# Fetching most of the expert routing weights through DRAM row broadcasts, instead of spreading them over the partitions on the tensor engine

A Trainium2 kernel in raw Bass, reviewed for correctness before it was run.

## The reference

~~~python
import numpy as np
import jax
import jax.numpy as jnp
def _softmax(x, axis=-1):
    return jax.nn.softmax(x, axis=axis)
def _gelu(x):
    return jax.nn.gelu(x, approximate=True)
def _silu(x):
    return jax.nn.silu(x)
def _sigmoid(x):
    return jax.nn.sigmoid(x)
def _layernorm(x, axis=-1, eps=1e-05):
    m = jnp.mean(x, axis=axis, keepdims=True)
    v = jnp.var(x, axis=axis, keepdims=True)
    return (x - m) / jnp.sqrt(v + eps)
def _scatter_add(tgt, idx, src, axis=0):
    return tgt.at[idx].add(src)
def _segment_sum(src, seg, n):
    return jax.ops.segment_sum(src, seg, n)
kernel_name = 'mk_vit_tower_d1_tok_img256_r4_03af98'
def setup_inputs(seed: int=0):
    np.random.seed(seed)
    _w = jnp.asarray
    def _rec_inputs():
        import jax
        import jax.numpy as jnp
        _rk = jax.random.key(seed)
        x = 7.22013e-05 + 1.00017 * jax.random.normal(jax.random.fold_in(_rk, 1), (4, 1, 1024, 64), jnp.float32)
        return x
    x = _rec_inputs()
    def _L0_tok_setup():
        import jax, jax.numpy as jnp
        import numpy as np
        T, D_IN, D_INT, D_OUT, B = (1024, 64, 64, 64, 8)
        key = jax.random.key(seed)
        ks = jax.random.split(key, 12)
        s_in = 1.0 / np.sqrt(D_IN)
        s_int = 1.0 / np.sqrt(D_INT)
        return {'x_batched': jax.random.normal(ks[0], (B, 1, T, D_IN), dtype=jnp.float32), 'd_gamma_batched': jax.random.uniform(ks[1], (T, T), dtype=jnp.float32), 'Wq': jax.random.uniform(ks[2], (D_IN, D_INT), jnp.float32, -s_in, s_in), 'bq': jax.random.uniform(ks[3], (D_INT,), jnp.float32, -s_in, s_in), 'Wk': jax.random.uniform(ks[4], (D_IN, D_INT), jnp.float32, -s_in, s_in), 'bk': jax.random.uniform(ks[5], (D_INT,), jnp.float32, -s_in, s_in), 'Wv': jax.random.uniform(ks[6], (D_IN, D_INT), jnp.float32, -s_in, s_in), 'bv': jax.random.uniform(ks[7], (D_INT,), jnp.float32, -s_in, s_in), 'Wo': jax.random.uniform(ks[8], (D_INT, D_OUT), jnp.float32, -s_int, s_int), 'bo': jax.random.uniform(ks[9], (D_OUT,), jnp.float32, -s_int, s_int), 'prelu_a': jnp.float32(0.25)}
    _L0_tok_all = _L0_tok_setup()
    _L0_tok_in = {k: v for k, v in _L0_tok_all.items() if k in ('d_gamma_batched', 'Wq', 'bq', 'Wk', 'bk', 'Wv', 'bv', 'Wo', 'bo', 'prelu_a')}
    del _L0_tok_all
    def _L0_attn_setup():
        import jax, jax.numpy as jnp
        import numpy as np
        B, N, C, H = (1024, 64, 64, 8)
        key = jax.random.key(seed)
        ks = jax.random.split(key, 6)
        return {'x': jax.random.normal(ks[0], (B, N, C), dtype=jnp.float32), 'qkv_w': jax.random.normal(ks[1], (C, 3 * C), dtype=jnp.float32) * 0.02, 'qkv_b': jax.random.normal(ks[2], (3 * C,), dtype=jnp.float32) * 0.02, 'proj_w': jax.random.normal(ks[3], (C, C), dtype=jnp.float32) * 0.02, 'proj_b': jax.random.normal(ks[4], (C,), dtype=jnp.float32) * 0.02, 'rpb_table': jax.random.normal(ks[5], (2 * N - 1, H), dtype=jnp.float32) * 0.02}
    _L0_attn_all = _L0_attn_setup()
    _L0_attn_in = {k: v for k, v in _L0_attn_all.items() if k in ('qkv_w', 'qkv_b', 'proj_w', 'proj_b', 'rpb_table')}
    del _L0_attn_all
    def _L0_ffn_setup():
        import jax, jax.numpy as jnp
        import numpy as np
        E = 8
        K = 2
        D = 64
        H = 128
        DOUT = 64
        EPS = 1e-05
        key = jax.random.key(seed)
        ks = jax.random.split(key, 9)
        s = 0.02
        return {'x': jax.random.normal(ks[0], (4, 2048, D), jnp.float32), 'gamma': 1.0 + 0.05 * jax.random.normal(ks[1], (D,), jnp.float32), 'beta': 0.05 * jax.random.normal(ks[2], (D,), jnp.float32), 'Wr': 0.01 * jax.random.normal(ks[3], (D, E), jnp.float32), 'br': jnp.zeros((E,), jnp.float32), 'W1': s * jax.random.normal(ks[4], (E, D, H), jnp.float32), 'b1': s * jax.random.normal(ks[5], (E, H), jnp.float32), 'W2': s * jax.random.normal(ks[6], (E, H, DOUT), jnp.float32), 'b2': s * jax.random.normal(ks[7], (E, DOUT), jnp.float32)}
    _L0_ffn_all = _L0_ffn_setup()
    _L0_ffn_in = {k: v for k, v in _L0_ffn_all.items() if k in ('gamma', 'beta', 'Wr', 'br', 'W1', 'b1', 'W2', 'b2')}
    del _L0_ffn_all
    return {'x': x, 'L0_tok_d_gamma_batched': _L0_tok_in['d_gamma_batched'], 'L0_tok_Wq': _L0_tok_in['Wq'], 'L0_tok_bq': _L0_tok_in['bq'], 'L0_tok_Wk': _L0_tok_in['Wk'], 'L0_tok_bk': _L0_tok_in['bk'], 'L0_tok_Wv': _L0_tok_in['Wv'], 'L0_tok_bv': _L0_tok_in['bv'], 'L0_tok_Wo': _L0_tok_in['Wo'], 'L0_tok_bo': _L0_tok_in['bo'], 'L0_tok_prelu_a': _L0_tok_in['prelu_a'], 'L0_attn_qkv_w': _L0_attn_in['qkv_w'], 'L0_attn_qkv_b': _L0_attn_in['qkv_b'], 'L0_attn_proj_w': _L0_attn_in['proj_w'], 'L0_attn_proj_b': _L0_attn_in['proj_b'], 'L0_attn_rpb_table': _L0_attn_in['rpb_table'], 'L0_ffn_gamma': _L0_ffn_in['gamma'], 'L0_ffn_beta': _L0_ffn_in['beta'], 'L0_ffn_Wr': _L0_ffn_in['Wr'], 'L0_ffn_br': _L0_ffn_in['br'], 'L0_ffn_W1': _L0_ffn_in['W1'], 'L0_ffn_b1': _L0_ffn_in['b1'], 'L0_ffn_W2': _L0_ffn_in['W2'], 'L0_ffn_b2': _L0_ffn_in['b2']}
def reference(x, L0_tok_d_gamma_batched, L0_tok_Wq, L0_tok_bq, L0_tok_Wk, L0_tok_bk, L0_tok_Wv, L0_tok_bv, L0_tok_Wo, L0_tok_bo, L0_tok_prelu_a, L0_attn_qkv_w, L0_attn_qkv_b, L0_attn_proj_w, L0_attn_proj_b, L0_attn_rpb_table, L0_ffn_gamma, L0_ffn_beta, L0_ffn_Wr, L0_ffn_br, L0_ffn_W1, L0_ffn_b1, L0_ffn_W2, L0_ffn_b2):
    import jax
    import jax.numpy as jnp
    def _L0_tok_ref(x_batched, d_gamma_batched, Wq, bq, Wk, bk, Wv, bv, Wo, bo, prelu_a):
        import jax, jax.numpy as jnp
        import numpy as np
        T, D_IN, D_INT, D_OUT, B = (1024, 64, 64, 64, 8)
        x = x_batched.reshape(x_batched.shape[0], T, D_IN)
        q = x @ Wq + bq
        k = x @ Wk + bk
        v = x @ Wv + bv
        scores = jnp.einsum('btd,bsd->bts', q, k)
        retained = jnp.einsum('bts,bsd->btd', d_gamma_batched * scores, v)
        y = retained @ Wo + bo
        out = jnp.where(y >= 0, y, prelu_a * y)
        return out
    def _L0_attn_ref(x, qkv_w, qkv_b, proj_w, proj_b, rpb_table):
        import jax, jax.numpy as jnp
        import numpy as np
        B, N, C, H = (1024, 64, 64, 8)
        Bw, Nw, Cd = x.shape
        nh = rpb_table.shape[1]
        dh = Cd // nh
        scale = dh ** (-0.5)
        qkv = (x @ qkv_w + qkv_b).reshape(Bw, Nw, 3, nh, dh)
        q, k, v = (qkv[:, :, 0], qkv[:, :, 1], qkv[:, :, 2])
        attn = jnp.einsum('bnhd,bmhd->bhnm', q * scale, k)
        coords = jnp.arange(Nw)
        rel_idx = coords[:, None] - coords[None, :] + (Nw - 1)
        bias = jnp.transpose(rpb_table[rel_idx], (2, 0, 1))
        attn = jax.nn.softmax(attn + bias[None], axis=-1)
        out = jnp.einsum('bhnm,bmhd->bnhd', attn, v).reshape(Bw, Nw, Cd)
        return out @ proj_w + proj_b
    def _L0_ffn_ref(x, gamma, beta, Wr, br, W1, b1, W2, b2):
        import jax, jax.numpy as jnp
        import numpy as np
        E = 8
        K = 2
        D = 64
        H = 128
        DOUT = 64
        EPS = 1e-05
        mu = jnp.mean(x, axis=-1, keepdims=True)
        var = jnp.mean(jnp.square(x - mu), axis=-1, keepdims=True)
        xn = (x - mu) * jax.lax.rsqrt(var + EPS) * gamma + beta
        logits = jnp.einsum('bsd,de->bse', xn, Wr) + br
        top_vals, top_idx = jax.lax.top_k(logits, K)
        w = jax.nn.softmax(top_vals, axis=-1)
        w_full = jnp.einsum('bsk,bske->bse', w, jax.nn.one_hot(top_idx, E, dtype=w.dtype))
        y = jnp.zeros(x.shape[:-1] + (DOUT,), x.dtype)
        for e in range(E):
            h = jax.nn.gelu(jnp.einsum('bsd,dh->bsh', xn, W1[e]) + b1[e], approximate=False)
            y_e = jnp.einsum('bsh,hd->bsd', h, W2[e]) + b2[e]
            y = y + y_e * w_full[..., e, None]
        return y
    h = _L0_tok_ref(x, L0_tok_d_gamma_batched, L0_tok_Wq, L0_tok_bq, L0_tok_Wk, L0_tok_bk, L0_tok_Wv, L0_tok_bv, L0_tok_Wo, L0_tok_bo, L0_tok_prelu_a)
    h = h + _L0_attn_ref(_layernorm(h, axis=-1), L0_attn_qkv_w, L0_attn_qkv_b, L0_attn_proj_w, L0_attn_proj_b, L0_attn_rpb_table)
    h = h + _L0_ffn_ref(_layernorm(h, axis=-1), L0_ffn_gamma, L0_ffn_beta, L0_ffn_Wr, L0_ffn_br, L0_ffn_W1, L0_ffn_b1, L0_ffn_W2, L0_ffn_b2)
    return h
_drawn_inputs = setup_inputs
def setup_inputs(seed=0):
    import zlib
    import numpy as np
    out = dict(_drawn_inputs(seed))
    spreads = {'L0_ffn_br': (0.0, 0.8)}
    factors = {'L0_tok_bo': 34.095,
     'L0_attn_qkv_w': 25.08,
     'L0_attn_qkv_b': 64.0,
     'L0_attn_proj_w': 23.877,
     'L0_attn_proj_b': 64.0,
     'L0_attn_rpb_table': 200.0,
     'L0_ffn_gamma': 8.0,
     'L0_ffn_beta': 21.542,
     'L0_ffn_Wr': 8.0,
     'L0_ffn_W1': 8.0,
     'L0_ffn_b1': 64.0,
     'L0_ffn_W2': 8.0,
     'L0_ffn_b2': 64.0}
    for name, (base, spread) in spreads.items():
        noise = np.random.default_rng([zlib.crc32(name.encode()), seed]).standard_normal(out[name].shape)
        drawn = base * np.exp(spread * noise) if base else spread * noise
        out[name] = jnp.asarray(drawn.astype(out[name].dtype))
    for name, factor in factors.items():
        out[name] = (out[name] * factor).astype(out[name].dtype)
    return out
~~~

## The kernel before

This version passed the check below.

Parts that the change does not touch are left out, as marked.

~~~python
import math
import numpy as np
import concourse.bass as bass
from concourse import mybir
from contextlib import ExitStack
def vit_tower_kernel(nc, x_t, gamma_t, tok_pack, aug_pack, up_pack, wide_pack, b2_rows, rpb_rev, out):
    fp32 = mybir.dt.float32
    bf16 = mybir.dt.bfloat16
    ALU = mybir.AluOpType
    ACT = mybir.ActivationFunctionType
    AX = mybir.AxisListType.X
    P = 128
    D, N_ALL = x_t.shape
    T = gamma_t.shape[0]
    B = N_ALL // T
    NT = T // P
    HALF = T // 2
    NH, RPB = rpb_rev.shape
    DH = D // NH
    G = B * NH
    PARTS = 3
    E = b2_rows.shape[0] // PARTS
    HID = wide_pack.shape[0]
    TERMS = 6
    ROWS = TERMS * DH
    UPPER = P // 2
    MAXROWS = ROWS + PARTS
    RING = 4
    VC = 32
    FW = 2 * P
    CH = 512
    NCH = N_ALL // CH
    WARM = (5, 2, 2)
    EPS = 1e-5
    SCALE = float(DH) ** -0.5
    LOWEST = -3.0e38
    UNITS = B * E
    PHASES = (slice(0, 1), slice(1, B - 1), slice(B - 1, B))
    TILES = tuple(slice(p.start * NT, p.stop * NT) for p in PHASES)
    ds = bass.ds
    qk_scratch = nc.dram_tensor("qk_parts", [2, G, DH, TERMS, T], bf16).ap()
    v_scratch = nc.dram_tensor("v_padded", [G, P, NT * VC], fp32).ap()
    o_scratch = nc.dram_tensor("outputs", [G, VC, T], fp32).ap()
    r_scratch = nc.dram_tensor("inverse_sums", [G, T], fp32).ap()
    m_scratch = nc.dram_tensor("maxima", [2, P * VC], bf16).ap()
    f_scratch = nc.dram_tensor("bias_parts", [G, PARTS, FW], bf16).ap()
    out_v = out.rearrange("(n p) d -> p n d", p=P)
    ctx = ExitStack()
    with ctx:
        def sb(name, shape, dt):
            return ctx.enter_context(nc.sbuf_tensor(name, shape, dt))
        def sem(name):
            return ctx.enter_context(nc.semaphore(name))
        gamma_sb = sb("gamma_sb", [P, NT, T], fp32)
        x_rows = sb("x_rows", [P, N_ALL], fp32)
        tok_w = sb("tok_w", [P, tok_pack.shape[1]], fp32)
        DC = D + 1
        wq_t, wk_t, wv_t = (tok_w[:, DC * i:DC * i + D] for i in range(3))
        bq_c, bk_c, bv_c = (tok_w[:, DC * i + D:DC * (i + 1)] for i in range(3))
        wo_s = tok_w[0:D, 3 * DC:3 * DC + D]
        w_fold = sb("w_fold", [P, P + 2 * DC + 1], fp32)
        wkq_d, wvo, vo_b, kq_b = (w_fold[:, a:z] for a, z in ((0, P), (P, P + DC), (P + DC, P + 2 * DC),
                                                              (P + 2 * DC, P + 2 * DC + 1)))
        bv_b = sb("bv_b", [D, 2, P], fp32)
        qkv_w = sb("qkv_w", [P, 3 * D], fp32)
# ... lines 66 to 68 left out
        UPS = E * HID
# ... lines 70 to 99 left out
        v_s = sb("v_s", [P, 2, NT, DC], fp32)
        gated = sb("gated", [P, 2, T], fp32)
        ret_t = sb("ret_t", [P, HALF], fp32)
        y_s = sb("y_s", [P, NT, D], fp32)
        neg_s = sb("neg_s", [P, NT, D], fp32)
# ... lines 105 to 112 left out
        rstd = sb("rstd", [P, 2, NT], fp32)
        hn_t = sb("hn_t", [P, HALF], fp32)
        qk_h = sb("qk_h", [P, T], bf16)
        qk_rest = sb("qk_rest", [P, T], fp32)
        qk_m = sb("qk_m", [P, T], bf16)
        qk_l = sb("qk_l", [P, T], bf16)
        v_pad = sb("v_pad", [P, NH, NT, VC], fp32)
        q_ring = sb("q_ring", [P, RING, T], bf16)
        k_ring = sb("k_ring", [P, RING, T], bf16)
        x_ring = sb("x_ring", [P, RING, PARTS, P], bf16)
        v_ring = sb("v_ring", [P, RING, NT, VC], fp32)
        probs = sb("probs", [P, 4, T], fp32)
        nmax = sb("nmax", [P, 2, NT], fp32)
        max_rest = sb("max_rest", [P, 2, NT], fp32)
        SQ = VC
# ... lines 128 to 131 left out
        inverse = sb("inverse", [P, B, D], fp32)
        inv_all = x_rows[:, 0:B * HALF].rearrange("p (b q) -> p b q", b=B)
        ao_all = sb("ao_all", [P, B, HALF], fp32)
        xf = gamma_sb[:, 0:2, :].rearrange("p a t -> p (a t)").rearrange("p (b n) -> p b n", b=B)
        wt = gamma_sb[:, 3, :].bitcast(bf16).rearrange("p (b n) -> p b n", b=B)
        ye_t = gamma_sb[:, 4, 0:HALF]
        lg = sb("lg", [P, B * NT, E], fp32)
        lg2 = sb("lg2", [P, B * NT, E], fp32)
        eq = sb("eq", [P, B * NT, E], fp32)
        hot1 = sb("hot1", [P, B * NT, E], fp32)
        hot2 = sb("hot2", [P, B * NT, E], fp32)
        top1 = sb("top1", [P, B * NT], fp32)
        top2 = sb("top2", [P, B * NT], fp32)
        rk = sb("rk", [P, B * NT], fp32)
        gap = sb("gap", [P, B * NT], fp32)
        e_gap = sb("e_gap", [P, B * NT], fp32)
        den = sb("den", [P, B * NT], fp32)
        w_top1 = sb("w_top1", [P, B * NT], fp32)
        w_top2 = sb("w_top2", [P, B * NT], fp32)
        w_full = sb("w_full", [P, B * NT, E], fp32)
        w_rest = sb("w_rest", [P, B * NT, E], fp32)
        e_base = sb("e_base", [P, B * NT], fp32)
        w_p = sb("w_p", [P, B, NT // 2, 2, UPPER], bf16)
        hid = probs[:, 0:2, :]
        hid_w = probs[:, 2:4, :]
        out_s = (y_s, neg_s)
        ps = ctx.enter_context(nc.psum_tensor("ps", [P, 8, 512], fp32))
        tok_w_loaded = sem("tok_w_loaded")
        wide_loaded = sem("wide_loaded")
        small_loaded = sem("small_loaded")
        aug_loaded = sem("aug_loaded")
        x_loaded = [sem(f"x_loaded{b}") for b in range(B)]
        gamma_loaded = [sem(f"gamma_loaded{i}") for i in range(NT // 2)]
        pool_seq = sem("pool_seq")
        dve_seq = sem("dve_seq")
        act_seq = sem("act_seq")
        consts_ready = sem("consts_ready")
        ident_ready = sem("ident_ready")
        warm_ready = sem("warm_ready")
        bv_spread = sem("bv_spread")
        tables_ready = sem("tables_ready")
        pads_ready = sem("pads_ready")
# ... lines 174 to 239 left out
        lg_read = sem("lg_read")
        gap_ready = sem("gap_ready")
        e_gap_ready = sem("e_gap_ready")
        w_split = sem("w_split")
        w_turned = sem("w_turned")
        w_t_copied = sem("w_t_copied")
        up_done = sem("up_done")
        gelu_done = sem("gelu_done")
        spread_done = sem("spread_done")
        hid_scaled = sem("hid_scaled")
        down_done = sem("down_done")
        ye_copied = sem("ye_copied")
        ffn_done = sem("ffn_done")
        out_ready = sem("out_ready")
        route_seq = sem("route_seq")
        res_seq = sem("res_seq")
        norm_seq = sem("norm_seq")
        y_seq = sem("y_seq")
        out_stored = [sem(f"out_stored{i}") for i in range(2)]
        N_OPERANDS = 5
        N_MAX_ROWS = 16
        S1A, S2A, PVB = 0, 4, 7
        def key_bank(s, j):
            return S2A + (2 if j else s % 2)
        Q_TERMS = (slice(0, 3), slice(3, 6, 2), slice(4, 5))
        K_TERMS = (slice(2, 5), slice(0, 6, 5), slice(1, 2))
        def v_bank(b):
            return 5 if b else 2
        def turn_bank(n):
            return 7 if n == B - 1 else 5
        def up_bank(k):
            return 0 if k % 2 else 2
        block = ctx.enter_context(nc.Block())
        @block.sync
        def _(sp):
            def load_twice(to, of, done):
                for j in range(2):
                    sp.dma_start(to[D * j:D * (j + 1), :], of).then_inc(done, 16)
            def load_x(b):
                cols = slice(T * b, T * (b + 1))
                load_twice(x_rows[:, cols], x_t[:, cols], x_loaded[b])
            load_twice(tok_w, tok_pack, tok_w_loaded)
            load_x(0)
            gamma_v = gamma_t.rearrange("(s p) t -> p s t", p=P)
            for i in range(NT // 2):
                sp.dma_start(gamma_sb[:, 2 * i:2 * i + 2, :], gamma_v[:, 2 * i:2 * i + 2, :]
                             ).then_inc(gamma_loaded[i], 16)
            load_x(1)
            sp.dma_start(wide_w[:, :], wide_pack).then_inc(wide_loaded, 16)
            load_twice(qkv_w, aug_pack[0:D, :], aug_loaded)
            sp.dma_start(qkv_b[:, :], aug_pack[D:D + 1, :]).then_inc(aug_loaded, 16)
# ... lines 291 to 301 left out
            def load_operands(g, u):
                for j in range(2):
                    rows = slice(UPPER * j, UPPER * j + ROWS)
                    for qk, ring in ((1, k_ring), (0, q_ring)):
                        sp.dma_start(ring[rows, u, :],
# ... lines 307 to 309 left out
                sp.dma_start(x_ring[:, u, :, :],
                             bass.AP(tensor=f_g.tensor, offset=f_g.offset, ap=[[1, P], [FW, PARTS], [1, P]])
                             ).then_inc(operands[u], 16)
            def load_values(g, u):
                sp.dma_start(v_ring[:, u, :, :],
                             v_scratch[ds(g, 1), :, :].rearrange("o p n -> (o p) n")).then_inc(values_loaded[u], 16)
            def send_max_rows(turned, par, u, between):
# ... lines 317 to 321 left out
                for j in range(2):
                    sp.dma_start(q_ring[UPPER * j + ROWS:UPPER * j + MAXROWS, u, HALF * j:HALF * (j + 1)],
                                 m_scratch[par, PARTS * HALF * j:PARTS * HALF * (j + 1)].rearrange(
                                     "(i n) -> i n", i=PARTS)).then_inc(max_rows[par][j], 16)
            def store_output(copied, par, g, u):
# ... lines 327 to 340 left out
            def load_inverse(b):
                sp.wait_ge(inverse_stored[b // (B - 1)], 16 * (1 if b == B - 1 else B - 1))
                for j in range(2):
                    of = r_scratch[NH * b:NH * (b + 1), HALF * j:HALF * (j + 1)]
                    sp.dma_start(inv_all[D * j:D * (j + 1), b, :],
                                 of.rearrange("h (o q) -> h o q", o=1).to_broadcast([NH, DH, HALF])
                                 ).then_inc(ao_loaded[b // (B - 1)], 16)
            for b in range(B):
# ... lines 349 to 376 left out
            def attend_sp(it, first, last):
                for u in range(RING):
                    loads = not (first and u == 0) and not (last and u > 0)
                    if last and u == 0:
                        for i in range(2):
# ... lines 382 to 388 left out
                        sp.wait_ge(exp_done[1], (it * RING + u) * NT + 1)
                        load_operands(it * RING + (u - 1 + RING), (u - 1) % RING)
                    def outputs_and_values():
                        if not (first and u == 0):
                            store_output(it + (2 if u else 1), (u - 1) % 2, it * RING + (u - 1), (u - 1) % RING)
                        if loads:
                            load_values(it * RING + (u - 1 + RING), (u - 1) % RING)
                    if last and u == RING - 1:
                        outputs_and_values()
                    else:
                        send_max_rows(it * 2 + (u + 1) // 2, (u + 1) % 2, (u + 1) % RING, outputs_and_values)
                    if last and u == 0:
                        for b in range(B - 1):
                            store_inverse(b)
            attend_sp(0, True, False)
            with sp.Fori(1, G // RING - 1) as it:
                attend_sp(it, False, False)
            attend_sp(G // RING - 1, False, True)
            store_output(G // RING + 1, (RING - 1) % 2, G - 1, RING - 1)
            for i in range(2):
                sp.wait_ge(o_stored[i], 16 * G // 2 + 1)
            load_sums(B - 1)
            store_inverse(B - 1)
            load_inverse(B - 1)
            for b in range(B):
                halves = 2 if b == B - 1 else 1
                rows = NT // halves
                for i in range(halves):
                    sp.wait_ge(out_ready, b + 1 + i)
                    cols = slice(NT // 2 // halves * i, NT // 2 // halves * (i + 1))
                    for j in range(2):
                        first = NT * b + NT // 2 * j
                        sp.dma_start(out_v[:, first + cols.start:first + cols.stop, :],
                                     out_s[b % 2][:, NT // 2 * j + cols.start:NT // 2 * j + cols.stop, :]
                                     ).then_inc(out_stored[b % 2], 16)
            sp.wait_ge(out_stored[0], 16 * 2 * (B // 2))
            sp.wait_ge(out_stored[1], 16 * 2 * (B // 2 + 1))
        @block.gpsimd
        def _(pool):
            seq = [0]
            def after(ins):
                seq[0] += 1
                ins.then_inc(pool_seq, 1)
                pool.wait_ge(pool_seq, seq[0])
            gp = nc.gpsimd
            def ones_where(m, base, pattern, mult):
                return gp.affine_select(out=m, in_=m, compare_op=ALU.not_equal, fill=1.0, base=base,
                                        pattern=pattern, channel_multiplier=mult)
            after(gp.memset(ident[:, :], 0.0))
            ones_where(ident[:, :], 0, [[-1, P]], 1).then_inc(ident_ready, 1)
            for m, value in ((f_diff[:, :], 0.0), (b2_p[:, :, :, :], 0.0),
                             (k_ring[UPPER // 2:UPPER, :, :], 1.0), (k_ring[UPPER + UPPER // 2:P, :, :], 1.0)):
                after(gp.memset(m, value))
            after(gp.memset(v_pad[:, :, :, :], 0.0))
# ... lines 443 to 457 left out
            pool.wait_ge(ident_ready, 1)
            gp.tensor_scalar(proj_diag[:, :], ident[0:D, 0:D], proj_b[0:D, :], None, ALU.mult).then_inc(diag_ready, 1)
            pool.wait_ge(tables_ready, 1)
            def power(n):
# ... lines 462 to 497 left out
            def scale_attention(b):
                pool.wait_ge(ao_loaded[b // (B - 1)], 4 * 16 * (1 if b == B - 1 else B - 1))
                gp.tensor_tensor(ao_all[:, b, :], ao_all[:, b, :], inv_all[:, b, :], ALU.mult).then_inc(ao_scaled, 1)
            def square_late(b):
                n = B + b
                pool.wait_ge(xc_ready, n + 1)
                pool.wait_ge(var_ready, n)
                gp.tensor_tensor(sq[:, :, :], xc[:, n % 2, :, :], xc[:, n % 2, :, :], ALU.mult).then_inc(sq_ready, 1)
            def exp_gap(h):
                pool.wait_ge(gap_ready, h + 1)
# ... lines 508 to 521 left out
        def _(act):
            A = nc.scalar
# ... lines 524 to 621 left out
            def gelu(k):
                act.wait_ge(up_done, k + 1)
                if k >= 2:
                    act.wait_ge(hid_scaled, k - 1)
                bank, e = up_bank(k), k % E
                A.activation(hid[:, k % 2, :], ps[:, bank:bank + 2, :].rearrange("p a n -> p (a n)"),
# ... lines 628 to 637 left out
            def norm_copy(b):
                act.wait_ge(xn_turned, b + 1)
                A.activation(xf[:, b, :], ps[:, 7, :], ACT.Identity, scale=gam_c, bias=bet_c).then_inc(xf_ready, 1)
            def weights_copy(h):
                batches = PHASES[h]
                n = batches.stop - batches.start
# ... lines 644 to 646 left out
            WITHIN = {E - 1: (weights_copy, 1), E + 1: (leave_ye, 0), E + 4: (norm_copy, B - 1),
# ... lines 648 to 659 left out
        def _(dve):
            V = nc.vector
# ... lines 662 to 679 left out
            def bias_high():
                dve.wait_ge(aug_loaded, 3 * 16)
                V.tensor_scalar(qkv_w[:, 0:D], qkv_w[:, 0:D], SCALE, None, ALU.mult).then_inc(qk_scaled, 1)
                dve.wait_ge(small_loaded, 3 * 16)
                dve.wait_ge(pads_ready, 1)
# ... lines 685 to 706 left out
            def norm_var(n):
# ... lines 708 to 711 left out
                V.tensor_scalar(vare[:, par, :], var[:, par, :], 1.0 / D if n < B else (1.0 + EPS) / D,
                                EPS if n < B else EPS * EPS, ALU.mult, ALU.add).then_inc(vare_ready, 1)
            def norm_scale(n):
                par = n % 2
                dve.wait_ge(rstd_ready, n + 1)
                dve.wait_ge(xc_ready, n + 1)
                V.tensor_tensor(hn[:, par, :, :].rearrange("p (c j) d -> p j c d", j=2),
                                xc[:, par, :, :].rearrange("p (j c) d -> p j c d", j=2),
                                rstd[:, par, :].rearrange("p (j c o) -> p j c o", j=2, o=1
                                                          ).to_broadcast([P, 2, NT // 2, D]),
                                ALU.mult).then_inc(hn_ready, 1)
            def row_max(g, s, par):
                dve.wait_ge(s1_ready, g * NT + (s + 1))
                bank = S1A + 2 * (s % 2)
                V.tensor_reduce(nmax[:, par, s:s + 1], ps[:, bank:bank + 2, :].rearrange("p a n -> p (a n)"),
                                AX, ALU.max, negate=True).then_inc(s1_reduced[s % 2], 1)
            def turn_maxima(n, par, sent):
                dve.wait_ge(max_split, n + 1)
# ... lines 730 to 733 left out
            def gate(b, s):
# ... lines 735 to 741 left out
                V.scalar_tensor_tensor(out=gated[:, s % 2, :],
                                       in0=ps[:, 2 * (s % 2):2 * (s % 2) + 2, :].rearrange("p a n -> p (a n)"),
                                       scalar=v_s[:, b % 2, s, D:DC], in1=gamma_sb[:, s, :], op0=ALU.add,
                                       op1=ALU.mult).then_inc(tok_gated, 1)
            def leave_v(b):
                dve.wait_ge(v_projected, b + 1)
# ... lines 748 to 755 left out
            def activate(n):
# ... lines 757 to 764 left out
                dve.wait_ge(y_read, n + 1)
                V.tensor_scalar(neg_s[:, :, :], y_s[:, :, :], 0.0, alpha, ALU.min, ALU.mult).then_inc(y_seq, 1)
                dve.wait_ge(y_seq, n + 1)
                V.scalar_tensor_tensor(out=h_n, in0=y_s[:, :, :], scalar=0.0, in1=neg_s[:, :, :],
                                       op0=ALU.max, op1=ALU.add).then_inc(h_ready, 1)
            def first_center(n):
                dve.wait_ge(h_ready, n + 1)
# ... lines 772 to 825 left out
            first_maxima(8, 2 * NT)
            def invert_sums(b):
                dve.wait_ge(sums_loaded[b // (B - 1)], 16 * (1 if b == B - 1 else B - 1))
                V.reciprocal(inverse[:, b, :], sums[:, b, :]).then_inc(sums_inverted, 1)
            def add_residual(b):
# ... lines 831 to 846 left out
            def norm_affine(b):
                dve.wait_ge(xn_turned, b + 1)
                V.tensor_scalar(xf[:, b, :], ps[:, 1, :], gam_c, bet_c, ALU.mult, ALU.add).then_inc(xf_ready, 1)
            def attend_dve(it, first, last):
                for u in range(RING):
                    g = it * RING + u
                    for s in range(NT):
                        if not (last and u >= RING - 2):
                            if s == 0:
                                dve.wait_ge(max_split, g + 1)
                            row_max(g + 2, s, u % 2)
                        if s == 0 and not (last and u == RING - 1):
                            turn_maxima(g + 1, (u + 1) % 2, None if first and u == 0 else
                                        ((u + 1) % 2, it * (2 * N_MAX_ROWS) + (u + 1) // 2 * N_MAX_ROWS))
                        if last and (u, s) == (0, 5):
                            for b in range(B - 1):
                                invert_sums(b)
            attend_dve(0, True, False)
            with dve.Fori(1, G // RING - 1) as it:
# ... lines 866 to 868 left out
            def tiles(m, h):
                return m[:, TILES[h]]
            def tiles_e(m, h):
                return m[:, TILES[h], :]
            def over_e(m, h):
                return tiles(m, h).rearrange("p (m o) -> p m o", o=1).to_broadcast([P, TILES[h].stop - TILES[h].start, E])
            def find_top(logits, top, h):
                step(V.tensor_reduce(tiles(top, h), tiles_e(logits, h), AX, ALU.max))
                step(V.tensor_tensor(tiles_e(eq, h), tiles_e(logits, h), over_e(top, h), ALU.is_equal))
            def pick_first(hot, h):
                step(V.tensor_tensor(tiles_e(eq, h), tiles_e(eq, h), tiles_e(rank, h), ALU.mult))
                step(V.tensor_reduce(tiles(rk, h), tiles_e(eq, h), AX, ALU.max))
                step(V.tensor_tensor(tiles_e(hot, h), tiles_e(rank, h), over_e(rk, h), ALU.is_equal))
            def logits_bias(b):
                dve.wait_ge(routed, b + 1)
                V.tensor_tensor(lg[:, NT * b:NT * (b + 1), :],
                                ps[:, 7 if b == B - 1 else 0, D * b:D * (b + 1)].rearrange("p (m e) -> p m e", e=E),
                                br_b.rearrange("p (o e) -> p o e", o=1).to_broadcast([P, NT, E]), ALU.add).then_inc(lg_read, 1)
            def first_choice(h):
                dve.wait_ge(lg_read, PHASES[h].stop)
                find_top(lg, top1, h)
                pick_first(hot1, h)
            def second_top(h):
                step(V.scalar_tensor_tensor(out=tiles_e(lg2, h), in0=tiles_e(hot1, h), scalar=LOWEST,
                                            in1=tiles_e(lg, h), op0=ALU.mult, op1=ALU.add))
                find_top(lg2, top2, h)
            def second_choice(h):
                V.tensor_tensor(tiles(gap, h), tiles(top2, h), tiles(top1, h), ALU.subtract).then_inc(gap_ready, 1)
                pick_first(hot2, h)
            def two_weights(h):
                dve.wait_ge(e_gap_ready, h + 1)
                step(V.tensor_scalar(tiles(den, h), tiles(e_gap, h), 1.0, None, ALU.add))
                step(V.reciprocal(tiles(w_top1, h), tiles(den, h)))
                step(V.tensor_tensor(tiles(w_top2, h), tiles(w_top1, h), tiles(e_gap, h), ALU.mult))
            def all_weights(h):
                step(V.tensor_tensor(tiles_e(hot1, h), tiles_e(hot1, h), over_e(w_top1, h), ALU.mult))
                step(V.tensor_tensor(tiles_e(hot2, h), tiles_e(hot2, h), over_e(w_top2, h), ALU.mult))
                step(V.tensor_tensor(tiles_e(w_full, h), tiles_e(hot1, h), tiles_e(hot2, h), ALU.add))
            def route_parts(h):
                p0, p1, p2 = (w_p[:, PHASES[h], :, :, E * i:E * (i + 1)].rearrange("p b c j e -> p (b c j) e")
                              for i in range(PARTS))
                full, rest = tiles_e(w_full, h), tiles_e(w_rest, h)
                step(V.tensor_copy(p0, full))
                step(V.tensor_tensor(rest, full, p0, ALU.subtract))
                step(V.tensor_copy(p1, rest))
                V.tensor_tensor(p2, rest, p1, ALU.subtract).then_inc(w_split, 1)
            def weights_copy(b):
                dve.wait_ge(w_turned, 1)
                V.tensor_copy(wt[:, b, :], ps[:, 1, :].bitcast(bf16)[:, 0:HALF]).then_inc(w_t_copied, 1)
            for stage, arg in ((add_residual, 0), (center, 0), (add_residual, 1), (center, 1), (variance, 0),
                               (add_residual, 2), (scale, 0), (variance, 1), (norm_affine, 0), (center, 2),
                               (scale, 1), (logits_bias, 0), (variance, 2), (norm_affine, 1), (first_choice, 0),
                               (scale, 2), (logits_bias, 1), (second_top, 0), (norm_affine, 2), (second_choice, 0),
                               (logits_bias, 2), (two_weights, 0), (all_weights, 0), (route_parts, 0),
                               (weights_copy, 0), (first_choice, 1), (second_top, 1)):
                stage(arg)
            def residual(b, half):
                whole = b < B - 1
                cols = slice(0, NT // 2) if whole else slice(NT // 4 * half, NT // 4 * (half + 1))
                bank = 0 if half else 7
                dve.wait_ge(ffn_done, b + 1 + half)
                if b >= 2 and not half:
                    dve.wait_ge(out_stored[b % 2], 16 * 2)
                ye_v = ps[:, bank, P * cols.start:P * cols.stop].rearrange("p (c j d) -> p j c d", j=2, d=D)
                h_v, out_h = (m.rearrange("p (j c) d -> p j c d", j=2)[:, :, cols, :]
                              for m in (h_all[:, NT * b:NT * (b + 1), :], out_s[b % 2][:, :, :]))
                V.tensor_tensor(out_h, ye_v, h_v, ALU.add).then_inc(out_ready, 1)
            WITHIN = {0: [(second_choice, 1)], 2: [(invert_sums, B - 1)], 4: [(two_weights, 1)], 5: [(all_weights, 1)],
                      6: [(route_parts, 1)], E: [(add_residual, B - 1), (center, B - 1)], E + 1: [(variance, B - 1)],
                      E + 2: [(scale, B - 1)], E + 6: [(logits_bias, B - 1), (first_choice, 2)],
                      E + 7: [(second_top, 2), (second_choice, 2)], 2 * E + 1: [(two_weights, 2), (all_weights, 2)],
                      2 * E + 2: [(route_parts, 2)]}
            for k in range(UNITS):
                dve.wait_ge(gelu_done, k + 1)
                dve.wait_ge(spread_done, k + 1)
                if k >= 2:
                    dve.wait_ge(down_done, k - 1)
                V.tensor_tensor(hid_w[:, k % 2, :], hid[:, k % 2, :],
                                ps[:, 4:6, :].rearrange("p a n -> p (a n)"), ALU.mult).then_inc(hid_scaled, 1)
                for stage, arg in WITHIN.get(k, []):
                    stage(arg)
                if k > E and k % E == 2:
                    residual(k // E - 1, 0)
            for half in range(2):
                residual(B - 1, half)
        @block.tensor
        def _(pe):
            mm = nc.tensor.matmul
            def turn_four(dst_bank, src, done):
                for c in range(NT // 2):
                    last = nc.tensor.transpose(ps[:, dst_bank, P * c:P * (c + 1)], src[:, P * c:P * (c + 1)],
                                               ident[:, :])
                last.then_inc(done, 1)
            def turn(src, bank, done):
                for m in range(NT):
                    c = m % (NT // 2)
                    last = nc.tensor.transpose(ps[0:D, bank + m // (NT // 2), P * c:P * (c + 1)], src(m), ident[:, :])
                last.then_inc(done, 1)
            def warm(times):
# ... lines 968 to 984 left out
            def x_half(b, j):
                return x_rows[D * j:D * (j + 1), T * b + HALF * j:T * b + HALF * (j + 1)]
            def project_k(b):
                pe.wait_ge(x_loaded[b], 2 * 16)
# ... lines 989 to 1151 left out
            def values(it, g, m, u):
                if m == 0 and not (isinstance(g, int) and g == 0):
                    pe.wait_ge(o_copied[(u - 1) % RING], it + (2 if u else 1))
                for j in range(2):
                    pe.wait_ge(exp_done[j], g * NT + (m + 2))
# ... lines 1157 to 1217 left out
            WITHIN = {(2, 1): [(project_attention, 0)], (2, 2): [(project_attention, 1)],
                      (2, 4): [(project_attention, 2)], (2, 6): [(turn_norm, 0)], (3, 0): [(logits, 0)],
                      (3, 1): [(turn_norm, 1)], (3, 2): [(logits, 1)], (3, 3): [(turn_norm, 2)], (3, 4): [(logits, 2)]}
            def attend_pe(it, first, last):
                for u in range(RING):
                    g = it * RING + u
                    ahead = not (last and u >= RING - 2)
                    start, end = first and u == 0, last and u == RING - 1
                    v = (u + 1) % RING
# ... lines 1227 to 1233 left out
                    for s in range(NT):
                        if s == NT - 1 and not end:
                            pe.wait_ge(max_rows[v % 2][0], it * (2 * N_MAX_ROWS) + ((u + 1) // 2 + 1) * N_MAX_ROWS)
                        if s == 0:
# ... lines 1238 to 1241 left out
                        if s + 1 < NT:
                            scores_by_key(s + 1, u, 0)
                        elif not end:
                            scores_by_key(0, v, 0)
                        if s == 0 and not start:
                            values(it, g - 1, NT - 2, (u - 1) % RING)
                        if s == 1 and not start:
                            values(it, g - 1, NT - 1, (u - 1) % RING)
                        if s > 1:
                            values(it, g, s - 2, u)
                        if ahead:
                            scores_upper(g + 2, s, (u + 2) % RING)
                            scores_lower(g + 2, s, (u + 2) % RING)
                        for stage, b in WITHIN.get((u, s), []) if last else []:
                            stage(b)
            attend_pe(0, True, False)
# ... lines 1258 to 1262 left out
            def up(k):
                b, e, bank = k // E, k % E, up_bank(k)
                if k == 0:
                    pe.wait_ge(res_seq, B - 1)
                if k == 1:
                    pe.wait_ge(w_t_copied, 1)
                    pe.wait_ge(lg_read, B - 1)
                if k >= 2:
                    pe.wait_ge(gelu_done, k - 1)
                if e == 0:
                    pe.wait_ge(xf_ready, b + 1)
                for j in range(2):
                    rows = slice(UPPER * j, UPPER * (j + 1))
                    last = mm(ps[:, bank + j, :], up_w[rows, HID * e:HID * (e + 1)], xf[rows, b, :],
                              start=True, stop=True)
                last.then_inc(up_done, 1)
            def spread(k):
                b, e = k // E, k % E
                if k:
                    pe.wait_ge(hid_scaled, k)
                if e == 0:
                    pe.wait_ge(w_t_copied, b + 1)
                for j in range(2):
                    rows = slice(UPPER * j, UPPER * (j + 1))
                    last = mm(ps[:, 4 + j, :], pick[rows, e, :], wt[rows, b, :], start=True, stop=True)
                last.then_inc(spread_done, 1)
            def down(k):
                b, e = k // E, k % E
                pe.wait_ge(hid_scaled, k + 1)
                if e == 0:
                    pe.wait_ge(ye_copied, b)
                    for i in range(PARTS):
                        mm(ps[:, 6, :], b2_p[:, i, :, :].rearrange("p j d -> p (j d)"), wt[:, b, :],
                           start=(i == 0), stop=False)
                for j in range(2):
                    last = mm(ps[D * j:D * (j + 1), 6, :], w2_s[:, e, :], hid_w[:, k % 2, HALF * j:HALF * (j + 1)],
                              start=False, stop=(e == E - 1))
                last.then_inc(down_done, 1)
            def finish(b):
# ... lines 1302 to 1310 left out
                if b < B - 1:
                    turn_four(7, ye_t, ffn_done)
                    return
                for half in range(2):
                    pe.wait_ge(ye_copied, b + 1 + half)
                    for c in range(NT // 4 * half, NT // 4 * (half + 1)):
                        last = nc.tensor.transpose(ps[:, 0 if half else 7, P * c:P * (c + 1)], ye_t[:, P * c:P * (c + 1)],
                                                   ident[:, :])
                    last.then_inc(ffn_done, 1)
            pe.wait_ge(b2_ready, 2)
            for j in range(2):
                pe.wait_ge(exp_done[j], G * NT + 1)
            WITHIN = {E - 1: (turn_weights, 1), E: (project_attention, B - 1), E + 1: (finish, 0),
                      E + 4: (turn_norm, B - 1), E + 5: (logits, B - 1), 2 * E + 1: (finish, 1),
                      2 * E + 3: (turn_weights, 2), 3 * E + 1: (finish, 2)}
            up(0)
            turn_weights(0)
            for k in range(UNITS):
                if k + 1 < UNITS:
                    up(k + 1)
                spread(k)
                if k:
                    down(k - 1)
                if k in WITHIN:
                    stage, arg = WITHIN[k]
                    stage(arg)
            down(UNITS - 1)
            finish(B - 1)
def kernel(**inputs):
    import concourse.bacc as bacc
    from concourse.bass_utils import run_bass_kernel_spmd
    a = {k: np.asarray(v) for k, v in inputs.items()}
    x = a["x"]
    tok = lambda n: a["L0_tok_" + n]
    att = lambda n: a["L0_attn_" + n]
    ffn = lambda n: a["L0_ffn_" + n]
    def aug(w, bias):
        return np.concatenate([w, bias.reshape(1, -1)], axis=0)
    def twice(w):
        return np.concatenate([w.reshape(w.shape[0], -1)] * 2, axis=0)
    w1 = ffn("W1")
    w2 = ffn("W2")
# ... lines 1353 to 1371 left out
    for name, v in arrays.items():
        v = np.ascontiguousarray(v)
        feeds[name] = v
        args.append(nc.dram_tensor(name, v.shape, mybir.dt.from_np(v.dtype), kind="ExternalInput").ap())
    out = nc.dram_tensor("out", (x.size // x.shape[-1], x.shape[-1]), mybir.dt.float32, kind="ExternalOutput").ap()
    vit_tower_kernel(nc, *args, out)
    r = run_bass_kernel_spmd(nc, [feeds], core_ids=[0])
    return r.results[0]["out"].reshape(x.shape[0], x.shape[2], x.shape[3])
~~~

## The change

In the feed-forward phase, each unit scales a [128, 1024] hidden tile by one expert's token weights, which PE used to spread into PSUM banks 4 and 5 with two matmuls. For 22 of the 32 units (`SENT`), DVE now turns `w_full` in 32x32 blocks. SP stores the result as rows in `w_scratch` and broadcasts the needed row over all partitions into the idle `gated` buffer. This takes those matmuls off PE and lets DVE multiply two SBUF operands. The output stores are interleaved with the weight loads on SP so that neither holds up the other.

~~~diff
--- before.py
+++ after.py
@@ -35,16 +35,18 @@
     SCALE = float(DH) ** -0.5
     LOWEST = -3.0e38
     UNITS = B * E
     PHASES = (slice(0, 1), slice(1, B - 1), slice(B - 1, B))
+    SENT = tuple(k for k in range(UNITS) if k % (E // 2) and k > 2)
     TILES = tuple(slice(p.start * NT, p.stop * NT) for p in PHASES)
     ds = bass.ds
     qk_scratch = nc.dram_tensor("qk_parts", [2, G, DH, TERMS, T], bf16).ap()
     v_scratch = nc.dram_tensor("v_padded", [G, P, NT * VC], fp32).ap()
     o_scratch = nc.dram_tensor("outputs", [G, VC, T], fp32).ap()
     r_scratch = nc.dram_tensor("inverse_sums", [G, T], fp32).ap()
     m_scratch = nc.dram_tensor("maxima", [2, P * VC], bf16).ap()
     f_scratch = nc.dram_tensor("bias_parts", [G, PARTS, FW], bf16).ap()
+    w_scratch = nc.dram_tensor("weight_rows", [B, NT * E, P], fp32).ap()
     out_v = out.rearrange("(n p) d -> p n d", p=P)
     ctx = ExitStack()
     with ctx:
         def sb(name, shape, dt):
@@ -151,8 +153,10 @@
         w_full = sb("w_full", [P, B * NT, E], fp32)
         w_rest = sb("w_rest", [P, B * NT, E], fp32)
         e_base = sb("e_base", [P, B * NT], fp32)
         w_p = sb("w_p", [P, B, NT // 2, 2, UPPER], bf16)
+        w_rows = sb("w_rows", [P, B, NT * E], fp32)
+        w_wide = gated
         hid = probs[:, 0:2, :]
         hid_w = probs[:, 2:4, :]
         out_s = (y_s, neg_s)
         ps = ctx.enter_context(nc.psum_tensor("ps", [P, 8, 512], fp32))
@@ -254,8 +258,11 @@
         route_seq = sem("route_seq")
         res_seq = sem("res_seq")
         norm_seq = sem("norm_seq")
         y_seq = sem("y_seq")
+        w_rows_ready = sem("w_rows_ready")
+        w_stored = sem("w_stored")
+        w_loaded = [sem(f"w_loaded{i}") for i in range(2)]
         out_stored = [sem(f"out_stored{i}") for i in range(2)]
         N_OPERANDS = 5
         N_MAX_ROWS = 16
         S1A, S2A, PVB = 0, 4, 7
@@ -268,8 +275,10 @@
         def turn_bank(n):
             return 7 if n == B - 1 else 5
         def up_bank(k):
             return 0 if k % 2 else 2
+        def spread_before(k):
+            return k - sum(n < k for n in SENT)
         block = ctx.enter_context(nc.Block())
         @block.sync
         def _(sp):
             def load_twice(to, of, done):
@@ -403,15 +412,34 @@
             attend_sp(0, True, False)
             with sp.Fori(1, G // RING - 1) as it:
                 attend_sp(it, False, False)
             attend_sp(G // RING - 1, False, True)
+            def store_weights(b):
+                sp.wait_ge(w_rows_ready, b + 1)
+                for q in range(4):
+                    rows = slice(VC * q, VC * (q + 1))
+                    sp.dma_start(w_scratch[b, :, rows].rearrange("(h r) t -> r h t", h=2),
+                                 w_rows[rows, b, :].rearrange("r (h t) -> r h t", h=2)).then_inc(w_stored, 16)
+            def load_weights(k):
+                i, b, e = SENT.index(k), k // E, k % E
+                if i >= 2:
+                    sp.wait_ge(hid_scaled, SENT[i - 2] + 1)
+                sp.wait_ge(w_stored, 16 * 4 * (b + 1))
+                for j in range(2):
+                    of = w_scratch[b, E * j + e, :]
+                    sp.dma_start(w_wide[:, i % 2, HALF * j:HALF * (j + 1)].rearrange("p (c n) -> p c n", n=P),
+                                 bass.AP(tensor=of.tensor, offset=of.offset, ap=[[0, P], [2 * E * P, NT // 2], [1, P]])
+                                 ).then_inc(w_loaded[i % 2], 16)
+            store_weights(0)
             store_output(G // RING + 1, (RING - 1) % 2, G - 1, RING - 1)
             for i in range(2):
                 sp.wait_ge(o_stored[i], 16 * G // 2 + 1)
             load_sums(B - 1)
+            for k in SENT[0:2]:
+                load_weights(k)
             store_inverse(B - 1)
             load_inverse(B - 1)
-            for b in range(B):
+            def store_result(b):
                 halves = 2 if b == B - 1 else 1
                 rows = NT // halves
                 for i in range(halves):
                     sp.wait_ge(out_ready, b + 1 + i)
@@ -420,8 +448,18 @@
                         first = NT * b + NT // 2 * j
                         sp.dma_start(out_v[:, first + cols.start:first + cols.stop, :],
                                      out_s[b % 2][:, NT // 2 * j + cols.start:NT // 2 * j + cols.stop, :]
                                      ).then_inc(out_stored[b % 2], 16)
+            for k in SENT[2:]:
+                if k == E + 1:
+                    for b in range(1, B - 1):
+                        store_weights(b)
+                load_weights(k)
+                if k == 2 * E + 3:
+                    store_weights(B - 1)
+                if k > E and k % E == 5:
+                    store_result(k // E - 1)
+            store_result(B - 1)
             sp.wait_ge(out_stored[0], 16 * 2 * (B // 2))
             sp.wait_ge(out_stored[1], 16 * 2 * (B // 2 + 1))
         @block.gpsimd
         def _(pool):
@@ -911,17 +949,20 @@
                 step(V.tensor_copy(p0, full))
                 step(V.tensor_tensor(rest, full, p0, ALU.subtract))
                 step(V.tensor_copy(p1, rest))
                 V.tensor_tensor(p2, rest, p1, ALU.subtract).then_inc(w_split, 1)
+            def weight_rows(b):
+                V.transpose(w_rows[:, b, :], w_full[:, NT * b:NT * (b + 1), :].rearrange("p m e -> p (m e)")
+                            ).then_inc(w_rows_ready, 1)
             def weights_copy(b):
                 dve.wait_ge(w_turned, 1)
                 V.tensor_copy(wt[:, b, :], ps[:, 1, :].bitcast(bf16)[:, 0:HALF]).then_inc(w_t_copied, 1)
             for stage, arg in ((add_residual, 0), (center, 0), (add_residual, 1), (center, 1), (variance, 0),
                                (add_residual, 2), (scale, 0), (variance, 1), (norm_affine, 0), (center, 2),
                                (scale, 1), (logits_bias, 0), (variance, 2), (norm_affine, 1), (first_choice, 0),
                                (scale, 2), (logits_bias, 1), (second_top, 0), (norm_affine, 2), (second_choice, 0),
                                (logits_bias, 2), (two_weights, 0), (all_weights, 0), (route_parts, 0),
-                               (weights_copy, 0), (first_choice, 1), (second_top, 1)):
+                               (weight_rows, 0), (weights_copy, 0), (first_choice, 1), (second_top, 1)):
                 stage(arg)
             def residual(b, half):
                 whole = b < B - 1
                 cols = slice(0, NT // 2) if whole else slice(NT // 4 * half, NT // 4 * (half + 1))
@@ -932,20 +973,25 @@
                 ye_v = ps[:, bank, P * cols.start:P * cols.stop].rearrange("p (c j d) -> p j c d", j=2, d=D)
                 h_v, out_h = (m.rearrange("p (j c) d -> p j c d", j=2)[:, :, cols, :]
                               for m in (h_all[:, NT * b:NT * (b + 1), :], out_s[b % 2][:, :, :]))
                 V.tensor_tensor(out_h, ye_v, h_v, ALU.add).then_inc(out_ready, 1)
-            WITHIN = {0: [(second_choice, 1)], 2: [(invert_sums, B - 1)], 4: [(two_weights, 1)], 5: [(all_weights, 1)],
+            WITHIN = {0: [(second_choice, 1)], 2: [(invert_sums, B - 1)], 4: [(two_weights, 1)], 5: [(all_weights, 1), (weight_rows, 1), (weight_rows, 2)],
                       6: [(route_parts, 1)], E: [(add_residual, B - 1), (center, B - 1)], E + 1: [(variance, B - 1)],
                       E + 2: [(scale, B - 1)], E + 6: [(logits_bias, B - 1), (first_choice, 2)],
-                      E + 7: [(second_top, 2), (second_choice, 2)], 2 * E + 1: [(two_weights, 2), (all_weights, 2)],
+                      E + 7: [(second_top, 2), (second_choice, 2)], 2 * E + 1: [(two_weights, 2), (all_weights, 2), (weight_rows, B - 1)],
                       2 * E + 2: [(route_parts, 2)]}
             for k in range(UNITS):
                 dve.wait_ge(gelu_done, k + 1)
-                dve.wait_ge(spread_done, k + 1)
                 if k >= 2:
                     dve.wait_ge(down_done, k - 1)
-                V.tensor_tensor(hid_w[:, k % 2, :], hid[:, k % 2, :],
-                                ps[:, 4:6, :].rearrange("p a n -> p (a n)"), ALU.mult).then_inc(hid_scaled, 1)
+                if k in SENT:
+                    i = SENT.index(k)
+                    dve.wait_ge(w_loaded[i % 2], 16 * 2 * (i // 2 + 1))
+                    weights = w_wide[:, i % 2, :]
+                else:
+                    dve.wait_ge(spread_done, spread_before(k) + 1)
+                    weights = ps[:, 4:6, :].rearrange("p a n -> p (a n)")
+                V.tensor_tensor(hid_w[:, k % 2, :], hid[:, k % 2, :], weights, ALU.mult).then_inc(hid_scaled, 1)
                 for stage, arg in WITHIN.get(k, []):
                     stage(arg)
                 if k > E and k % E == 2:
                     residual(k // E - 1, 0)
@@ -1278,9 +1324,9 @@
                 last.then_inc(up_done, 1)
             def spread(k):
                 b, e = k // E, k % E
                 if k:
-                    pe.wait_ge(hid_scaled, k)
+                    pe.wait_ge(hid_scaled, max(n for n in range(k) if n not in SENT) + 1)
                 if e == 0:
                     pe.wait_ge(w_t_copied, b + 1)
                 for j in range(2):
                     rows = slice(UPPER * j, UPPER * (j + 1))
@@ -1327,9 +1373,10 @@
             turn_weights(0)
             for k in range(UNITS):
                 if k + 1 < UNITS:
                     up(k + 1)
-                spread(k)
+                if k not in SENT:
+                    spread(k)
                 if k:
                     down(k - 1)
                 if k in WITHIN:
                     stage, arg = WITHIN[k]
~~~

## The check

The check is the build for the chip, then a run in the instruction-level simulator with its race detector on. The run must end, and the outputs must be finite and agree with the reference within bounds. The ways it can end:

A. it passes
B. a data race: two accesses to the same memory (SBUF, PSUM or DRAM) that nothing orders, a PSUM bank conflict among them
C. a semaphore race: a wait that different increments can meet, or an increment or clear that is not ordered with a wait and can change what the wait sees
D. deadlock or hang: instructions wait on each other for ever, whether the build finds the cycle, the simulator stops, or the run times out
E. NaN or inf turns up in an output or on the way
F. wrong values: finite, but they differ from the reference by more than the check allows
G. a read of memory that was never written or still holds another tile's data, or an access out of bounds
H. the build refuses the kernel: no space, an operand or instruction that the hardware rules do not allow, or a check of the builder such as low-precision accumulation
I. the chip stops the program with an error

## The review, before the run

`E` = 8, `NT` = 8, `B` = 4. `SENT` is 3, 5, 6, 7, 9, 10, 11, 13 … 31, which is 22 units. Units 0, 1, 2, 4, 8, 12 … 28 still use PE.

**Layout: safe.**
- The block transpose gives `w_rows[32q+r, b, 32h+t] = w_full[32q+t, 32h+r]`. The store puts that at `w_scratch[b, 32h+r, 32q+t]`, so row `m*E+e` holds tile m, expert e.
- The load reads rows `E*j + e + 2*E*c`, which is tile 2c+j, into column `HALF*j + 128c + n`.
- The old path ordered tiles the same way, through `"p b c j e -> p (b c j) e"`.
- The highest row is 63, so nothing is out of bounds. All of it is fp32, so no DMA casts, and the weights are exact rather than three bf16 parts.

**PSUM banks 4 and 5: safe.** `spread(k)` waits for the last earlier unit that is not in `SENT`. `spread_before(4) + 1` = 4 matches the fourth spread.

**PE stages: safe.** The wait lost with a skipped spread is repeated by `down(k-1)`, which waits `hid_scaled >= k` before any `WITHIN` stage. All units with e == 0 keep their spread, and so their `w_t_copied` wait.

**`w_wide` (old `gated`): safe.** Its token-phase use is long over. The load of item i waits `hid_scaled >= SENT[i-2] + 1`, so the half has been read. `w_loaded` is split by parity, and load i+2 is issued only after DVE has passed its wait for load i.

**Deadlock: none found.**
- `store_weights(0)` needs only stages that precede unit 0.
- `invert_sums(B-1)` comes at unit 2, before any sent unit.
- `store_result(0)` follows load 13 and needs the residual at unit 10. `store_result(1)` follows load 21, in time for the last residual.
- The final `out_stored` totals are still 64 and 96.

**`w_rows_ready`: safe.** DVE alone raises it, in the order 0, 1, 2, 3, after `all_weights` has been stepped.

**`w_stored`: least trusted.** Each `store_weights(b)` issues four DMAs of 16, all on this one semaphore. Loads wait with `sp.wait_ge(w_stored, 16 * 4 * (b + 1))`.
- Batch 0: the wait is for 64, and only 64 has been issued. This is sound.
- Batch 3: the wait is for 256, which is the full total. This is sound.
- Batches 1 and 2: at k == 9, `for b in range(1, B - 1): store_weights(b)` issues eight DMAs back to back. Between the two batches stands only the wait for `w_rows_ready`, which orders the transpose and not the first batch's stores. Then `load_weights(9)` waits for 128 while up to 192 can arrive.

Batch 2's four stores can supply part of the 64 counts that were meant for batch 1. The Trainium skill's DMA page says that the engines post completion counts independently, that DMAs on one queue are not ordered in completion, and that two in-flight DMAs sharing a semaphore can satisfy a threshold early. The wait for 128 therefore does not prove that `w_scratch[1]` has landed before the broadcast reads it. The `hid_scaled >= 7` wait before it orders nothing among the stores.

The rest of the kernel avoids this pattern. `load_inverse` waits for the whole group with `16 * (1 if b == B - 1 else B - 1)`, and `x_loaded`, `gamma_loaded` and `out_stored` are split. A wait for 192 for both middle batches, or one semaphore per batch, would close the gap.

If the simulator completes the DMAs in order, the values would still be right, so the race detector is what should object. It could also report the unordered DRAM read as a data race.

**Build:** `w_rows` adds 1 KiB per partition, plus four semaphores. An fp32 DVE transpose of [128, 64] is an operand form not seen elsewhere in the visible code.

Chances: A 14%, B 12%, C 62%, D 3%, E 1%, F 2%, G 1%, H 4%, I 1%.

Forecast: C.

## The result

The version failed with a semaphore race.

~~~text
SemaphoreRace: SP (I-523) waits for semaphore $231 w_stored >= 128, which can be met by SP (I-512) (incremented it to 80), SP (I-513) (incremented it to 96), SP (I-514) (incremented it to 112), SP (I-515) (incremented it to 128) and also by SP (I-517) (incremented it to 144), SP (I-518) (incremented it to 160), SP (I-519) (incremented it to 176), SP (I-520) (incremented it to 192): on hardware the wait may pass after either.
~~~

## The repair

A later version passed the same check. Against the failing version:

~~~diff
--- before.py
+++ after.py
@@ -254,19 +254,19 @@
         down_done = sem("down_done")
         ye_copied = sem("ye_copied")
         ffn_done = sem("ffn_done")
         out_ready = sem("out_ready")
         route_seq = sem("route_seq")
         res_seq = sem("res_seq")
         norm_seq = sem("norm_seq")
         y_seq = sem("y_seq")
         w_rows_ready = sem("w_rows_ready")
-        w_stored = sem("w_stored")
+        w_stored = [sem(f"w_stored{b}") for b in range(B)]
         w_loaded = [sem(f"w_loaded{i}") for i in range(2)]
         out_stored = [sem(f"out_stored{i}") for i in range(2)]
         N_OPERANDS = 5
         N_MAX_ROWS = 16
         S1A, S2A, PVB = 0, 4, 7
         def key_bank(s, j):
             return S2A + (2 if j else s % 2)
         Q_TERMS = (slice(0, 3), slice(3, 6, 2), slice(4, 5))
         K_TERMS = (slice(2, 5), slice(0, 6, 5), slice(1, 2))
@@ -412,24 +412,24 @@
             attend_sp(0, True, False)
             with sp.Fori(1, G // RING - 1) as it:
                 attend_sp(it, False, False)
             attend_sp(G // RING - 1, False, True)
             def store_weights(b):
                 sp.wait_ge(w_rows_ready, b + 1)
                 for q in range(4):
                     rows = slice(VC * q, VC * (q + 1))
                     sp.dma_start(w_scratch[b, :, rows].rearrange("(h r) t -> r h t", h=2),
-                                 w_rows[rows, b, :].rearrange("r (h t) -> r h t", h=2)).then_inc(w_stored, 16)
+                                 w_rows[rows, b, :].rearrange("r (h t) -> r h t", h=2)).then_inc(w_stored[b], 16)
             def load_weights(k):
                 i, b, e = SENT.index(k), k // E, k % E
                 if i >= 2:
                     sp.wait_ge(hid_scaled, SENT[i - 2] + 1)
-                sp.wait_ge(w_stored, 16 * 4 * (b + 1))
+                sp.wait_ge(w_stored[b], 16 * 4)
                 for j in range(2):
                     of = w_scratch[b, E * j + e, :]
                     sp.dma_start(w_wide[:, i % 2, HALF * j:HALF * (j + 1)].rearrange("p (c n) -> p c n", n=P),
                                  bass.AP(tensor=of.tensor, offset=of.offset, ap=[[0, P], [2 * E * P, NT // 2], [1, P]])
                                  ).then_inc(w_loaded[i % 2], 16)
             store_weights(0)
             store_output(G // RING + 1, (RING - 1) % 2, G - 1, RING - 1)
             for i in range(2):
                 sp.wait_ge(o_stored[i], 16 * G // 2 + 1)
~~~

## Why

**The fault.** All batches' weight stores raise one semaphore. `store_weights(b)` issues four DMAs, each with `.then_inc(w_stored, 16)`, so a batch adds 64. `load_weights` waits with `sp.wait_ge(w_stored, 16 * 4 * (b + 1))`, a running total over batches. On its own, such a total proves that batch b has landed only if no later batch's store is issued before the wait passes.

That condition is broken at unit 9, where `E` = 8:

- SP reaches `if k == E + 1:` and runs `store_weights(b)` for b = 1 and b = 2, and only then `load_weights(k)`.
- Batch 0 has already brought the count to 64, and earlier loads waited for all of it.
- Batch 1's four stores account for 80, 96, 112 and 128. Batch 2's four account for 144, 160, 176 and 192. These are the two groups in the message, I-512 to I-515 and I-517 to I-520.
- The single instruction number between the groups fits the one wait that separates them, `sp.wait_ge(w_rows_ready, b + 1)`. That wait orders the DVE transpose, and says nothing about batch 1's stores.
- The first load after them belongs to batch 1 and waits for 16 * 4 * 2 = 128, while up to 192 is on its way.

No wait orders the eight stores' completions, and their counts come from 16 engines that finish independently. Early counts of batch 2's stores can make up for counts of batch 1's stores that are still missing when the sum reaches 128. The wait can then pass with part of `w_scratch[1]` not yet written, and the broadcast DMAs read rows that can include that part.

The other batch 1 loads, units 10, 11 and 13 to 15, wait for the same 128, and the load of unit 10 has the same gap. The waits of the other batches hold. Batch 0 waits for 64 with 64 issued, and batch 3 for 256 with 256 issued. The first batch 2 load, unit 17, waits for 192 with 192 issued. `store_weights(B - 1)` follows the load of unit 19, so the loads of 21 to 23 wait for 192 with up to 256 issued. By then unit 17's wait has already proved the 192.

**The repair.** All three changed lines belong to it.

- `w_stored = [sem(f"w_stored{b}") for b in range(B)]` gives each batch its own semaphore.
- `.then_inc(w_stored[b], 16)` sends a batch's counts only there.
- `sp.wait_ge(w_stored[b], 16 * 4)` waits for the whole total that the semaphore can ever reach, so it can pass only when all four stores of that batch have landed.

This cures the fault and does not merely quiet the check. The missing order between batch 1's stores and the read of `w_scratch[1]` now exists. It also removes the harmless overlap at units 21 to 23. The repaired version passed, so the layout, the buffer reuse and the order of work on SP, which it left alone, were sound enough for the check.

Waiting for 192 before the batch 1 loads would also match the count to everything issued at that point. That is not run.

**Not settled.** The message names one wait. Whether the checker would also have objected to the later waits for 128 or 192, or reported the DRAM read as a data race, is not shown. Nor is it shown whether the failing version's values would have been wrong in the simulator.

## On a chip

It could do harm: batch 1's broadcast could read `w_scratch[1]` before all its columns were stored, and units of that batch would then be scaled by whatever the missing columns held. This rests on the Trainium skill's DMA page, which reports stale data on trn2 when two in-flight DMAs share a semaphore and early completions of the later one fill the count; how often it would happen in this kernel is not shown.

## The review in hindsight

The review forecast C and named the exact wait. The deciding step was to compare each threshold with what had been issued by then: "`load_weights(9)` waits for 128 while up to 192 can arrive." It also saw that the `w_rows_ready` wait between the two batches orders the transpose and not the stores. One of its two proposed cures, a semaphore per batch, is the repair that passed.

One small gap remains. The same comparison was not made for units 21 to 23, which wait for 192 after batch 3's stores have been issued. It turns out harmless, because unit 17's wait had already proved the 192, but that line of reasoning is absent from the review.

## What to carry to other kernels

When several groups of DMAs add to one semaphore, compare each wait's threshold with everything that may have been issued before the wait can pass. If more can arrive than is waited for, and no earlier wait has already proved that the group has landed, completions of a later group can stand in for an earlier one. Look for this where a loop issues two groups back to back before the first consumer. Give each group its own semaphore and wait for its full total.
